# A change to a kernel

A Trainium2 kernel in raw Bass. Each change is traced through the code before it is run; then its result is given, and at the end why.

## The kernel

This version passes the check below. Parts that the changes do not touch are left out, as marked.

~~~python
from contextlib import ExitStack
import numpy as np
import concourse.bass as bass
from concourse import mybir
F32 = mybir.dt.float32
F16 = mybir.dt.float16
BF16 = mybir.dt.bfloat16
I32 = mybir.dt.int32
U32 = mybir.dt.uint32
ALU = mybir.AluOpType
ACT = mybir.ActivationFunctionType
AX = mybir.AxisListType
P = 128
EPS = 1e-5
def at_least(eng, sem, count):
    if isinstance(count, int) and count <= 0:
        return
    eng.wait_ge(sem, count)
def lm_tower(nc, x, table, proj, Wq, bq, Wk, bk, Wv, bv, Wg, bg, We, be, W1, b1, W2, b2, Wp, bp, gamma, beta, out):
    B, S = x.shape
    VOCAB, RANK = table.shape
    D = proj.shape[0]
    G, E = We.shape[0], We.shape[2]
    H = W1.shape[3]
    NT = B * S // P
    TOKENS = NT * P
    CB = S // P
    DR = D - P
    D1 = D + 1
    R1 = RANK + 1
    EX = G * E
    K = 2
    HC = H // P
    C = 1 + G
    SLOTS = 4
    ROUNDS = -(-(K * TOKENS // P + EX - 1) // SLOTS)
    ST = ROUNDS * SLOTS
    STP = ST + 2 * SLOTS
    OWN = 20
    EARLY = (B - 2) * CB
    FULL = K * TOKENS // P // SLOTS
    assert (CB, RANK, K) == (2, 64, 2) and HC * P == H and S == CB * P
    ROW = 200
    x_rows = nc.dram_tensor("x_rows", [TOKENS, ROW], F32).ap()
    y_rows = nc.dram_tensor("y_rows", [K * TOKENS + SLOTS * P, D], F32).ap()
    with ExitStack() as ctx:
        def sb(name, shape, dt=F32):
            return ctx.enter_context(nc.sbuf_tensor(name, shape, dt))
        def sem(name):
            return ctx.enter_context(nc.semaphore(name))
        diff = sb("diff", [P, P])
        ident = sb("ident", [P, P])
        before = sb("before", [P, P], BF16)
        ones = sb("ones", [P, P], BF16)
# ... lines 55 to 67 left out
        PT = sb("PT", [P, CB, D])
# ... lines 69 to 74 left out
        M1T = sb("M1T", [P, R1])
        M2 = sb("M2", [P, D])
        gate_m = sb("gate_m", [P, C, 4])
        gate_r = sb("gate_r", [DR, C, 4])
# ... lines 79 to 90 left out
        lh = sb("lh", [P, 2, CB, R1])
        lT = sb("lT", [P, 2, CB * P])
        gram = sb("gram", [P, 2, R1])
        gv = sb("gv", [P, 2, D])
        bb = sb("bb", [P, 2, D])
        x2 = sb("x2", [P, NT, ROW])
        x2T_m = sb("x2T_m", [P, 2, CB * P])
        x2T_r = sb("x2T_r", [DR, 2, CB * P])
        stats = sb("stats", [P, 2, CB, 6])
        mv = sb("mv", [P, 3, CB, 2])
# ... lines 101 to 106 left out
        hot_own = sem("hot_own")
        lg_read, experts_counted, experts_mm, tokens_known = (sem(n) for n in (
            "lg_read", "experts_counted", "experts_mm", "tokens_known"))
        lx = sb("lx", [P, NT * C, 4])
        r4 = sb("r4", [P, NT * C])
# ... lines 112 to 122 left out
        both = sb("both", [P, NT, EX], BF16)
        wg_ = sb("wg_", [P, NT, G])
        wk = sb("wk", [P, K, NT])
        total = sb("total", [P, EX, NT])
        upto = sb("upto", [P, EX, NT])
        count_i = sb("count_i", [P, 2, EX], I32)
        tiles_e = sb("tiles_e", [P, EX])
        end_e = sb("end_e", [P, EX])
        unit = sb("unit", [P, EX])
        base_e = sb("base_e", [P, EX])
        run_i = sb("run_i", [P, 2, SLOTS - 1], I32)
        run = sb("run", [P, SLOTS - 1])
        run_end = sb("run_end", [P, SLOTS - 1])
        run_step = sb("run_step", [P, SLOTS - 1])
        skipped = sb("skipped", [P, SLOTS - 1])
        tile_of = sb("tile_of", [P, 1])
        beyond = sb("beyond", [P, SLOTS - 1, K * NT])
        moved = sb("moved", [P, K * NT])
        step_of = sb("step_of", [P, K * NT])
        past = sb("past", [P, EX])
        expert_f = sb("expert_f", [P, 1])
        expert = sb("expert", [1, STP], I32)
        tiles_used = sb("tiles_used", [1, 1], I32)
        place = sb("place", [P, NT, EX])
        placed = sb("placed", [P, K, NT, EX])
        slot_f = sb("slot_f", [P, K * NT])
        slot_i = sb("slot_i", [P, K * NT], I32)
        slot_t = sb("slot_t", [P, 2, K * NT], I32)
        slot_p = sb("slot_p", [P, 2, K * NT])
        inv = sb("inv", [P, 4, ST])
        token_of = sb("token_of", [P, STP], I32)
        dest_of = sb("dest_of", [P, ST], I32)
        mixw = sb("mixw", [P, NT, D + EX + 1])
        wsel = sb("wsel", [P, NT, EX])
        token_i = [sb(f"token_i{u}", [P, 1], I32) for u in range(SLOTS)]
        dest_i = [sb(f"dest_i{u}", [P, 1], I32) for u in range(SLOTS)]
        xg = [sb(f"xg{u}", [P, ROW]) for u in range(SLOTS)]
        xs_m = [sb(f"xs_m{u}", [P, P]) for u in range(2)]
        xs_r = [sb(f"xs_r{u}", [DR + 1, P]) for u in range(2)]
        W1_m = [sb(f"W1_m{u}", [P, H]) for u in range(SLOTS)]
        W1_r = [sb(f"W1_r{u}", [DR + 1, H]) for u in range(SLOTS)]
        W2_s = [sb(f"W2_s{u}", [P, HC, D]) for u in range(SLOTS)]
        hT = [sb(f"hT{u}", [P, H]) for u in range(2)]
        yo = [sb(f"yo{u}", [P, D]) for u in range(SLOTS)]
        ys = sb("ys", [P, K, NT, D])
        room = ys[:, 0, :, :].rearrange("p i d -> p (i d)").bitcast(F16)
        hot_lane = room[:, 0:K * NT * P].rearrange("p (m l) -> p m l", l=P)
        hot_tile = room[:, K * NT * P:K * NT * (P + ST)].rearrange("p (m t) -> p m t", t=ST)
        mixT_m = sb("mixT_m", [P, 2, P])
        mixT_r = sb("mixT_r", [DR + EX + 1, 2, P])
        nm = sb("nm", [P, CB])
        idle = sb("idle", [P, 8])
        fin = ys[:, 0, :, :]
        pA = [ctx.enter_context(nc.psum_tensor(f"pA{u}", [P, 1024], F32)) for u in range(2)]
        pX = [ctx.enter_context(nc.psum_tensor(f"pX{u}", [P, 512], F32)) for u in range(2)]
        pY = [ctx.enter_context(nc.psum_tensor(f"pY{u}", [P, 512], F32)) for u in range(2)]
        ps_low = pA[0][:, 0:P]
        ps_lg = pA[0][:, P:P + NT * C * 4]
        ps_hc = pA[0][:, 512:512 + CB * D].rearrange("p (c d) -> p c d", c=CB)
        ps_lT = pA[1][0:R1, 0:CB * P]
        ps_x2m, ps_x2r = pA[1][:, 512:512 + CB * P], pA[1][0:DR, 512 + CB * P:1024]
        ps_g = pX[0][0:R1, 0:R1]
        ps_v = pX[0][0:R1, P:P + D]
        ps_b = pY[0][0:R1, 0:D]
        ps_o = pY[1][:, 0:CB * D].rearrange("p (c d) -> p c d", c=CB)
        ps_pr = pA[1][:, 0:D]
        ps_mean = pA[1][0:D // 2, 512:512 + RANK]
        ps_w = [ps[0:D // 2, 0:2 * D].rearrange("p (b n) -> p b n", b=2) for ps in (pX[0], pY[0], pY[1])]
        ps_m2 = pY[1][0:RANK, 0:D]
        ps_kq = pY[0][0:D // 2, 0:4 * RANK].rearrange("p (m a r) -> p m a r", m=2, a=2)
        ps_m1 = pY[1][0:R1, 0:R1]
        ps_2m, ps_2r = pY[0][:, D:D + EX], pY[0][0:DR, D + EX:D + 2 * EX]
        ps_2p = pY[1][0:EX, 0:D]
        ps_rank = pX[0][:, 0:NT * EX].rearrange("p (i e) -> p i e", e=EX)
        ps_tot = pX[1][:, 0:NT * EX].rearrange("p (i e) -> p i e", e=EX)
        ps_inv = pY[0][:, 0:ST]
        ps_expert_row = pY[1][0:1, 0:P]
        ps_experts = pY[1][0:1, 0:STP]
        ps_y = [[pY[c][:, 0:D] for c in range(CB)]] + [[pA[u][:, 512 * c:512 * c + D] for c in range(CB)] for u in range(2)]
        ids_in = sem("ids_in")
        gathered = [sem(f"gathered{b}") for b in range(B)]
        proj_in, vkq_in, gate_in, tail_in, b2_in, b2p_in = (sem(n) for n in (
            "proj_in", "vkq_in", "gate_in", "tail_in", "b2_in", "b2p_in"))
        consts, idle_set = sem("consts"), sem("idle_set")
        dve_done = sem("dve_done")
        masks = sem("masks")
        zeros, PT_done = sem("zeros"), sem("PT_done")
        projT_mm, projT_ev, mean_mm, PcT_done, Pc_done = (sem(n) for n in (
            "projT_mm", "projT_ev", "mean_mm", "PcT_done", "Pc_done"))
        vkqT_mm, vkqT_ev, M2_mm, M2_ev, kq_mm, kq_ev, M1_mm, M1_ev, kq_bias = (sem(n) for n in (
            "vkqT_mm", "vkqT_ev", "M2_mm", "M2_ev", "kq_mm", "kq_ev", "M1_mm", "M1_ev", "kq_bias"))
        b2T_mm, b2T_ev, b2p_mm, b2p_ev = (sem(n) for n in ("b2T_mm", "b2T_ev", "b2p_mm", "b2p_ev"))
        low_mm, low_ev = sem("low_mm"), sem("low_ev")
        h_mm, h_read, l_done = sem("h_mm"), sem("h_read"), sem("l_done")
        var12, sd12 = sem("var12"), sem("sd12")
        lT_mm, lT_ev = sem("lT_mm"), sem("lT_ev")
        gram_mm, gram_ev = sem("gram_mm"), sem("gram_ev")
        gv_mm, gv_ev = sem("gv_mm"), sem("gv_ev")
        bb_mm, bb_ev = sem("bb_mm"), sem("bb_ev")
        att_mm, h2_ev, x2_done = sem("att_mm"), sem("h2_ev"), sem("x2_done")
        x2_out = sem("x2_out")
        x2T_mm, x2T_ev = sem("x2T_mm"), sem("x2T_ev")
        logits = sem("logits")
        lg_ready, lg_exp = sem("lg_ready"), sem("lg_exp")
        picked, counted = sem("picked"), sem("counted")
        hot, hot_t, inv_mm, routed, pool_done, slots_known, ends_known, experts_known, proj_twice = (sem(n) for n in (
            "hot", "hot_t", "inv_mm", "routed", "pool_done", "slots_known", "ends_known", "experts_known", "proj_twice"))
        resid = sem("resid")
        token_copied, dest_copied, pool_passed = sem("token_copied"), sem("dest_copied"), sem("pool_passed")
        tok_in = [sem(f"tok_in{u}") for u in range(SLOTS)]
        w_in = [sem(f"w_in{u}") for u in range(SLOTS)]
        sent = [sem(f"sent{u}") for u in range(SLOTS)]
        xs_mm, xs_ev, up_mm, gelu_done, down_mm, y_ev = (sem(n) for n in (
# ... lines 236 to 248 left out
        STEPS = B + 3
        def stage(s, off):
            return 0 <= s - off < B
        def norms(s):
            return slice(0 if stage(s, 0) else 1, 2 if stage(s, 2) else 1)
        def tiles_in_use(eng):
            eng.wait_ge(experts_known, 1)
            return eng.value_load(tiles_used[0:1, 0:1], min_val=FULL * SLOTS, max_val=ST)
        block = ctx.enter_context(nc.Block())
        @block.sync
        def _(sp):
            with nc.allow_non_contiguous_dma(reason="small weights and ids"):
                sp.dma_start(ids[:, :].rearrange("p (b c) -> p b c", c=CB),
                             x.rearrange("b (p c) -> p b c", c=CB)).then_inc(ids_in, 16)
# ... lines 263 to 267 left out
                sp.wait_ge(zeros, 1)
                sp.dma_start(M2[RANK:R1, :], bv.rearrange("(a d) -> a d", a=1)).then_inc(vkq_in, 16)
                we = We.rearrange("g d e -> d g e")
                sp.dma_start(gate_m[:, 0, :], Wg[0:P, :]).then_inc(gate_in, 16)
                sp.dma_start(gate_r[:, 0, :], Wg[P:D, :]).then_inc(gate_in, 16)
                sp.dma_start(gate_m[:, 1:C, :], we[0:P]).then_inc(gate_in, 16)
                sp.dma_start(gate_r[:, 1:C, :], we[P:D]).then_inc(gate_in, 16)
                sp.dma_start(gate_b[:, 0, :], bg.partition_broadcast(P)).then_inc(gate_in, 16)
                sp.dma_start(gate_b[:, 1:C, :], be.partition_broadcast(P)).then_inc(gate_in, 16)
                sp.dma_start(b2_s[:, :], b2.rearrange("g e d -> (g e) d")).then_inc(b2_in, 16)
                sp.dma_start(Wp_m[:, :], Wp[0:P, :]).then_inc(b2_in, 16)
# ... lines 279 to 282 left out
            for b in range(B):
                sp.wait_ge(x2_done, b + 1)
                sp.dma_start(x_store[:, CB * b:CB * b + CB, :], x2[:, CB * b:CB * b + CB, :]).then_inc(x2_out, 16)
            sp.wait_ge(b2p_ev, 1)
            sp.dma_start(Wp_r[DR:DR + EX, :], b2p[:, :]).then_inc(b2p_in, 16)
            sp.wait_ge(experts_known, 1)
            def load(t, u):
                e = sp.value_load(expert[0:1, bass.ds(t, 1)], min_val=0, max_val=EX - 1)
                sp.dma_start(W1_m[u][:, :], W1_e[bass.ds(e, 1), 0:P, :].rearrange("a d h -> (a d) h")).then_inc(w_in[u], 16)
                sp.dma_start(W1_r[u][0:DR, :], W1_e[bass.ds(e, 1), P:D, :].rearrange("a d h -> (a d) h")).then_inc(w_in[u], 16)
                sp.dma_start(W1_r[u][DR:DR + 1, :], b1_e[bass.ds(e, 1), :]).then_inc(w_in[u], 16)
                sp.dma_start(W2_s[u][:, :, :].rearrange("p j d -> p (j d)"), W2_e[bass.ds(e, 1)].rearrange("a p n -> (a p) n")).then_inc(w_in[u], 16)
# ... lines 295 to 298 left out
            def body(t, u):
                v = (u + SLOTS - 1) % SLOTS
                sp.wait_ge(down_mm, t)
                new = sp.value_load(expert[0:1, bass.ds(t + SLOTS - 1, 1)], min_val=0, max_val=EX - 1)
                old = sp.value_load(expert[0:1, bass.ds(t - 1, 1)], min_val=0, max_val=EX - 1)
                with sp.If(new != old):
                    load(t + SLOTS - 1, v)
                with sp.Else():
                    sp.sem_inc(w_in[v], 64)
# ... lines 308 to 328 left out
        def _(pool):
            iota = dict(allow_small_or_imprecise_dtypes=True)
            pool.iota(diff[:, :], [[1, P]], base=0, channel_multiplier=-1, **iota).then_inc(consts, 1)
            pool.iota(step_i[:, 0:1], [[0, 1]], base=0, channel_multiplier=1).then_inc(consts, 1)
# ... lines 333 to 343 left out
            pool.wait_ge(tail_in, 48)
            pool.wait_ge(x2_done, B)
            pool.tensor_tensor(h2[:, :, :], h2[:, :, :], bet[:, :].unsqueeze(1).to_broadcast([P, NT, D]),
                               ALU.add).then_inc(resid, 1)
# ... lines 348 to 351 left out
            def linked(ins):
                steps[0] += 1
                ins.then_inc(pool_done, 1)
                pool.wait_ge(pool_done, steps[0])
# ... lines 356 to 363 left out
            while width:
                into = past[:, 0:width] if width > 1 else expert_f[:, :]
                linked(pool.tensor_tensor(into, past[:, 0:width], past[:, width:2 * width], ALU.add))
                width //= 2
            pool.tensor_scalar(expert_f[:, :], expert_f[:, :], float(EX - 1), None, ALU.min).then_inc(experts_counted, 1)
            pool.wait_ge(steps_known, 1)
            rows = row_id[:, :, :].rearrange("p k i -> p (k i)")
# ... lines 371 to 375 left out
            def gather(t, u):
                pool.tensor_copy(token_i[u][:, :], token_of[:, bass.ds(t, 1)]).then_inc(token_copied, 1)
                pool.wait_ge(token_copied, t + 1)
                pool.sem_inc(pool_passed, 1)
                pool.indirect_dma_start(xg[u][:, :], None, x_rows, bass.IndirectOffsetOnAxis(
                    ap=token_i[u][:, :].bitcast(U32), axis=0)).then_inc(tok_in[u], 16)
            for t in range(SLOTS + 1):
                at_least(pool, xs_mm, t - SLOTS + 1)
                gather(t, t % SLOTS)
            pool.wait_ge(routed, 1)
            def body(t, u, i):
                pool.wait_ge(xs_mm, t + 2)
                gather(t + SLOTS + 1, (u + 1) % SLOTS)
                at_least(pool, sent[u], 16 * i)
                pool.tensor_copy(dest_i[u][:, :], dest_of[:, bass.ds(t, 1)]).then_inc(dest_copied, 1)
                pool.wait_ge(dest_copied, t + 1)
                pool.wait_ge(y_ev, t + 1)
                pool.sem_inc(pool_passed, 1)
                pool.indirect_dma_start(y_rows, bass.IndirectOffsetOnAxis(
                    ap=dest_i[u][:, :].bitcast(U32), axis=0), yo[u][:, :], None).then_inc(sent[u], 16)
            for u in range(SLOTS):
                body(u, u, 0)
            with pool.Fori(1, FULL) as i:
                for u in range(SLOTS):
                    body(i * SLOTS + u, u, i)
            used = tiles_in_use(pool)
            with pool.Fori(FULL, ROUNDS) as i:
                for u in range(SLOTS):
                    with pool.If(used > i * SLOTS + u):
                        body(i * SLOTS + u, u, i)
            for u in range(SLOTS):
                pool.wait_ge(sent[u], (used + (SLOTS - 1 - u)) // SLOTS * 16)
                pool.wait_ge(tok_in[u], (used + (2 * SLOTS - u)) // SLOTS * 16)
            pool.sem_inc(moe_done, 1)
            for b in range(B - 1):
                tiles = slice(CB * b, CB * b + CB)
                pool.wait_ge(z_done, CB * b + CB)
                pool.tensor_tensor(fin[:, tiles, :], fin[:, tiles, :], gam[:, :].unsqueeze(1).to_broadcast([P, CB, D]),
                                   ALU.mult).then_inc(gam_done, 1)
                pool.wait_ge(gam_done, b + 1)
                pool.tensor_tensor(fin[:, tiles, :], fin[:, tiles, :], h2[:, tiles, :], ALU.add).then_inc(fin_done, 1)
        @block.scalar
        def _(act):
            def copy(dst, src, s=None):
                ins = nc.scalar.activation(dst, src, ACT.Copy)
                if s is not None:
                    ins.then_inc(s, 1)
            loads = [0]
            def load_table(function):
                loads[0] += 1
                nc.scalar.activation(idle[:, loads[0]:loads[0] + 1], idle[:, 0:1], function)
            def exponentials(lo, hi):
                act.wait_ge(lg_ready, 1 if lo == 0 else 2)
                nc.scalar.activation(lg[:, C * lo:C * hi, :], lx[:, C * lo:C * hi, :], ACT.Exp).then_inc(lg_exp, 1)
            act.wait_ge(projT_mm, 1)
            act.wait_ge(zeros, 1)
            copy(projT[:, :].rearrange("q (p a) -> q a p", a=2), ps_pr.rearrange("q (a p) -> q a p", a=2), projT_ev)
            act.wait_ge(projT_ev, 1)
            for c in range(CB):
                rows = slice(c * RANK, (c + 1) * RANK)
                copy(PT[rows, c, :], projT[rows, :], PT_done)
            act.wait_ge(idle_set, 1)
            load_table(ACT.Sqrt)
            def low_turned(b):
                act.wait_ge(low_mm, b + 1)
                copy(lowT[:, b, :], ps_low, low_ev)
            low_turned(0)
            for s in range(STEPS):
                if s == 0:
                    for m in range(3):
                        act.wait_ge(vkqT_mm, m + 1)
                        copy(vkqT[:, m, :, :], ps_w[m], vkqT_ev)
                if stage(s, 3):
                    b = s - 3
                    act.wait_ge(x2T_mm, b + 1)
                    at_least(act, logits, b - 1)
                    copy(x2T_m[:, b % 2, :], ps_x2m)
                    copy(x2T_r[:, b % 2, :], ps_x2r, x2T_ev)
                if stage(s, 2):
                    b = s - 2
                    act.wait_ge(att_mm, b + 1)
                    copy(h2[:, CB * b:CB * b + CB, :], ps_o, h2_ev)
                if stage(s, 1):
                    b = s - 1
                    act.wait_ge(gram_mm, b + 1)
                    at_least(act, gv_mm, b - 1)
                    copy(gram[0:R1, b % 2, :], ps_g, gram_ev)
                    act.wait_ge(lT_mm, b + 1)
                    at_least(act, att_mm, b - 1)
                    copy(lT[0:R1, b % 2, :], ps_lT, lT_ev)
                if s == 1:
                    act.wait_ge(M2_mm, 1)
                    copy(M2[0:RANK, :].rearrange("q (p a) -> q a p", a=2), ps_m2.rearrange("q (a p) -> q a p", a=2), M2_ev)
                    act.wait_ge(kq_mm, 1)
                    copy(kq[:, :, :, 0:RANK], ps_kq, kq_ev)
                if s == B + 1:
                    exponentials(0, EARLY)
                    load_table(ACT.Sqrt)
                if stage(s, 0) or stage(s, 2):
                    act.wait_ge(var12, s + 1)
                    ns = norms(s)
                    nc.scalar.activation(sd[:, ns, :], ve[:, ns, :], ACT.Sqrt).then_inc(sd12, 1)
                if s == B + 1:
                    load_table(ACT.Exp)
                if stage(s, 1):
                    b = s - 1
                    act.wait_ge(gv_mm, b + 1)
                    at_least(act, bb_mm, b - 1)
                    copy(gv[0:R1, b % 2, :], ps_v, gv_ev)
                if stage(s, -1):
                    low_turned(s + 1)
                if s == 1:
                    act.wait_ge(M1_mm, 1)
                    nc.scalar.activation(M1T[0:R1, :], ps_m1, ACT.Copy, scale=float(D) ** -0.5).then_inc(M1_ev, 1)
                if stage(s, 1):
                    b = s - 1
                    act.wait_ge(bb_mm, b + 1)
                    at_least(act, att_mm, b - 1)
                    copy(bb[0:R1, b % 2, :], ps_b, bb_ev)
                if s == B:
                    load_table(ACT.Exp)
            act.wait_ge(b2T_mm, 1)
            copy(b2T_m[:, :], ps_2m)
            copy(b2T_r[:, :], ps_2r, b2T_ev)
            exponentials(EARLY, NT)
            load_table(ACT.Gelu)
            act.wait_ge(b2p_mm, 1)
            copy(b2p[:, :], ps_2p, b2p_ev)
            act.wait_ge(experts_mm, 1)
            copy(expert[:, :], ps_experts)
            copy(tiles_used[:, :], end_e[0:1, EX - 1:EX], experts_known)
            def body(t, u):
                v = u % 2
                act.wait_ge(up_mm, t + 1)
                at_least(act, down_mm, t - 1)
                nc.scalar.activation(hT[v][:, :], pA[v][:, 0:H], ACT.Gelu).then_inc(gelu_done, 1)
            for u in range(SLOTS):
                body(u, u)
            with act.Fori(1, FULL) as i:
                for u in range(SLOTS):
                    body(i * SLOTS + u, u)
            used = tiles_in_use(act)
            with act.Fori(FULL, ROUNDS) as i:
                for u in range(SLOTS):
                    with act.If(used > i * SLOTS + u):
                        body(i * SLOTS + u, u)
            load_table(ACT.Sqrt)
            def scaled(i):
                act.wait_ge(ys_in[i // CB], 16)
                nc.scalar.activation(ys[:, 0, i, :], ys[:, 0, i, :], ACT.Copy, scale=wk[:, 0, i:i + 1]).then_inc(y1w, 1)
            def turned_mix(j):
                act.wait_ge(mixT_mm, j + 1)
                at_least(act, proj_mm, j - 1)
                copy(mixT_m[:, j % 2, :], pX[j % 2][:, 0:P])
                copy(mixT_r[:, j % 2, :], pX[j % 2][0:DR + EX + 1, P:2 * P], mixT_ev)
            for i in range(CB):
                scaled(i)
            for i in range(CB):
                scaled(CB + i)
                turned_mix(i)
            for i in range(CB):
                scaled(2 * CB + i)
                turned_mix(CB + i)
            for b in range(B):
                act.wait_ge(var3, b + 1)
                nc.scalar.activation(sd[:, 2, :], ve[:, 2, :], ACT.Sqrt).then_inc(sd3, 1)
                if b + 3 < B:
# ... lines 543 to 553 left out
        def _(dve):
            made = [0]
            def link(ins):
                made[0] += 1
                ins.then_inc(dve_done, 1)
                dve.wait_ge(dve_done, made[0])
            for buffer in (PcT, PT, M1T, M2, lT, gram, gv, bb):
                ins = nc.vector.memset(buffer[:], 0.0)
            ins.then_inc(zeros, 1)
# ... lines 563 to 565 left out
            nc.vector.memset(idle[:, :], 1.0).then_inc(idle_set, 1)
            nc.vector.memset(x2[:, :, D:ROW], 1.0)
            nc.vector.memset(mixw[:, :, D + EX:D + EX + 1], 1.0)
            nc.vector.memset(mean_w[:, :], 1.0 / D)
            link(nc.vector.memset(lh[:, :, :, RANK:R1], 1.0))
            nc.vector.memset(carry[:, :, 0:1], 0.0)
            dve.wait_ge(consts, 1)
            nc.vector.tensor_scalar(ident[:, :], diff[:, :], 0.0, None, ALU.is_equal).then_inc(masks, 1)
            dve.wait_ge(proj_in, 16)
            nc.vector.tensor_copy(proj_s[:, :, 1, :], proj_s[:, :, 0, :]).then_inc(proj_twice, 1)
# ... lines 576 to 595 left out
            def root_input(n, ready):
                nc.vector.tensor_scalar(ve[:, n, :], mv[:, n, :, 1], EPS, 0.25, ALU.add, ALU.mult).then_inc(ready, 1)
            def newton(n):
                link(nc.vector.tensor_tensor(tn[:, n, :], rs[:, n, :], ve[:, n, :], ALU.mult))
                return nc.vector.tensor_tensor(tn[:, n, :], tn[:, n, :], sd[:, n, :], ALU.add)
            def inverse_root(n, root, count):
                dve.wait_ge(root, count)
                link(nc.vector.reciprocal(rs[:, n, :], sd[:, n, :]))
                link(newton(n))
                link(nc.vector.reciprocal(rs[:, n, :], tn[:, n, :]))
            V = nc.vector
            def exponents(lo, hi, n):
                rows = slice(C * lo, C * hi)
                N = C * (hi - lo)
                lg_v = lg[:, rows, :].rearrange("p (i c) e -> p i (c e)", c=C)
                dve.wait_ge(logits, hi // CB)
                V.tensor_tensor(lg_v, ps_lg[:, 4 * C * lo:4 * C * hi].rearrange("p (i n) -> p i n", n=4 * C),
                                gate_b[:, :, :].rearrange("p c e -> p (c e)").unsqueeze(1).to_broadcast([P, hi - lo, 4 * C]),
                                ALU.add).then_inc(lg_read, 1)
                dve.wait_ge(lg_read, n)
                link(V.tensor_reduce(r4[:, rows], lg[:, rows, :], AX.X, ALU.max))
                V.tensor_tensor(lx[:, rows, :], lg[:, rows, :], r4[:, rows].unsqueeze(2).to_broadcast([P, N, 4]),
                                ALU.subtract).then_inc(lg_ready, 1)
            def probabilities(lo, hi, n):
                rows = slice(C * lo, C * hi)
                N = C * (hi - lo)
                dve.wait_ge(lg_exp, n)
                link(V.tensor_reduce(r4[:, rows], lg[:, rows, :], AX.X, ALU.add))
                link(V.reciprocal(r4[:, rows], r4[:, rows]))
                link(V.tensor_tensor(pr_v[:, rows, :], lg[:, rows, :], r4[:, rows].unsqueeze(2).to_broadcast([P, N, 4]),
                                     ALU.mult))
            def top(chosen, best, prob, n, keys, kbest):
                link(V.tensor_reduce(best, prob, AX.X, ALU.max))
                link(V.tensor_tensor(chosen, prob, best.unsqueeze(2).to_broadcast([P, n, 4]), ALU.is_equal))
                link(V.tensor_tensor(keys, chosen, rank4[:, :].unsqueeze(1).to_broadcast([P, n, 4]), ALU.mult))
                link(V.tensor_reduce(kbest, keys, AX.X, ALU.max))
                return V.tensor_tensor(chosen, keys, kbest.unsqueeze(2).to_broadcast([P, n, 4]), ALU.is_equal)
            def pick(lo, hi):
                rows, tiles, n = slice(C * lo, C * hi), slice(lo, hi), hi - lo
                link(top(first_v[:, rows, :], pmax_v[:, rows], pr_v[:, rows, :], C * n, key[:, rows, :], kmax[:, rows]))
                link(V.scalar_tensor_tensor(out=pg2[:, tiles, :], in0=first[:, tiles, 0, :], scalar=-4.0,
                                            in1=pr[:, tiles, 0, :], op0=ALU.mult, op1=ALU.add))
                link(top(second[:, tiles, :], gmax2[:, tiles], pg2[:, tiles, :], n, key[:, 0:n, :], kmax[:, 0:n]))
                for k, group in enumerate((first[:, tiles, 0, :], second[:, tiles, :])):
                    ins = V.tensor_tensor(sel[:, k, tiles, :].rearrange("p i (g e) -> p i g e", g=G),
                                          group.unsqueeze(3).to_broadcast([P, n, G, E]), first[:, tiles, 1:C, :], ALU.mult)
                link(ins)
                return V.tensor_tensor(both[:, tiles, :], sel[:, 0, tiles, :], sel[:, 1, tiles, :], ALU.add)
            for s in range(STEPS):
                if stage(s, 0):
                    dve.wait_ge(h_mm, s + 1)
                    for c in range(CB):
# ... lines 648 to 650 left out
                if s == B + 1:
                    dve.wait_ge(gate_in, 96)
                    dve.wait_ge(consts, 9)
                    exponents(0, EARLY, 1)
                if stage(s, 2):
                    b = s - 2
                    dve.wait_ge(h2_ev, b + 1)
                    for c in range(CB):
                        ins = V.bn_stats(stats[:, 1, c, :], h2[:, CB * b + c, :])
                    link(ins)
                if stage(s, 0) or stage(s, 2):
                    ns = norms(s)
                    for n in range(ns.start, ns.stop):
# ... lines 664 to 667 left out
                    if s == B + 1:
                        probabilities(0, EARLY, 1)
                    inverse_root(ns, sd12, s + 1)
                if stage(s, 0):
                    b = s
                    at_least(dve, lT_mm, b - 1)
                    for c in range(CB):
                        ins = V.tensor_scalar(lh[:, b % 2, c, 0:RANK], emb[:, CB * b + c, :], rs[:, 0, c:c + 1], None, ALU.mult)
                    ins.then_inc(l_done, 1)
                if stage(s, 2):
                    b = s - 2
                    for c in range(CB):
                        ins = V.tensor_scalar(x2[:, CB * b + c, 0:D], h2[:, CB * b + c, :], mv[:, 1, c, 0:1],
                                              rs[:, 1, c:c + 1], ALU.subtract, ALU.mult)
                    ins.then_inc(x2_done, 1)
            pick(0, EARLY)
            exponents(EARLY, NT, 2)
            probabilities(EARLY, NT, 2)
            pick(EARLY, NT).then_inc(picked, 1)
            dve.wait_ge(counted, 1)
            link(V.tensor_copy(total[:, :, :], ps_tot.rearrange("p i e -> p e i")))
# ... lines 689 to 714 left out
            def hot_lanes(ms):
                for m in ms:
                    V.tensor_scalar(hot_lane[:, m, :], lane[:, :], slot_p[:, 1, m:m + 1], None, ALU.is_equal).then_inc(hot, 1)
# ... lines 718 to 733 left out
            HALF = OWN // 2
# ... lines 735 to 764 left out
            def turned(t, v):
                dve.wait_ge(xs_mm, t + 1)
                at_least(dve, up_mm, t - 1)
                V.tensor_copy(xs_m[v][:, :], pX[v][:, 0:P])
                V.tensor_copy(xs_r[v][:, :], pX[v][0:DR + 1, P:2 * P]).then_inc(xs_ev, 1)
            turned(0, 0)
            turned(1, 1)
            def body(t, u, i):
                v = u % 2
                turned(t + 2, v)
                dve.wait_ge(down_mm, t + 1)
                at_least(dve, sent[u], 16 * i)
                V.tensor_copy(yo[u][:, :], pY[v][:, 0:D]).then_inc(y_ev, 1)
            for u in range(SLOTS):
# ... lines 779 to 788 left out
            def mix(i):
                dve.wait_ge(y1w, i + 1)
                V.scalar_tensor_tensor(out=mixw[:, i, 0:D], in0=ys[:, 1, i, :], scalar=wk[:, 1, i:i + 1],
                                       in1=ys[:, 0, i, :], op0=ALU.mult, op1=ALU.add).then_inc(mix_done, 1)
# ... lines 793 to 822 left out
        def _(pe):
            def two(out_ap, m_l, m_r, r_l, r_r):
                pe.matmul(out_ap, m_l, r_l, start=True, stop=False)
                return pe.matmul(out_ap, m_r, r_r, start=False, stop=True)
            pe.wait_ge(masks, 2)
            half = ident[0:D // 2, 0:D // 2]
            pe.wait_ge(proj_twice, 1)
            for a in range(2):
                mm = pe.transpose(ps_pr[:, a * D // 2:(a + 1) * D // 2],
                                  proj_s[:, a, :, :].rearrange("p c r -> p (c r)"), half)
            mm.then_inc(projT_mm, 1)
            for a in range(2):
                mm = pe.matmul(ps_mean, mean_w[:, :], proj_s[:, a, 0, :], start=(a == 0), stop=(a == 1))
            mm.then_inc(mean_mm, 1)
            def turn_weights():
                pe.wait_ge(vkq_in, 96)
                pe.wait_ge(PcT_done, 1)
                for m in range(3):
                    for c in range(2):
                        for a in range(2):
                            mm = pe.transpose(ps_w[m][:, c, a * D // 2:(a + 1) * D // 2], vkq[:, m, a, c:D:2], half)
                    mm.then_inc(vkqT_mm, 1)
            def halves(out_ap, lhsT, rhs):
                for c in range(2):
                    mm = pe.matmul(out_ap, lhsT(c), rhs(c), start=(c == 0), stop=(c == 1))
                return mm
            def products_of_weights():
                pe.wait_ge(Pc_done, 1)
                pe.wait_ge(vkqT_ev, 3)
                halves(ps_m2, lambda c: Pc[:, c, :], lambda c: vkqT[:, 0, c, :]).then_inc(M2_mm, 1)
                for m in range(2):
                    for a in range(2):
                        mm = halves(ps_kq[:, m, a, :], lambda c: vkqT[:, 1 + m, c, a * D // 2:(a + 1) * D // 2],
                                    lambda c: Pc[:, c, :])
                mm.then_inc(kq_mm, 1)
            def low_turn(b):
                pe.wait_ge(gathered[b], 16 * CB)
                at_least(pe, low_ev, b)
                pe.transpose(ps_low, emb[:, CB * b:CB * b + CB, :].rearrange("p c r -> p (c r)"),
                             ident[:, :]).then_inc(low_mm, 1)
            def token_logits(b, c):
                i = CB * b + c
                return two(ps_lg[:, i * 4 * C:(i + 1) * 4 * C], x2T_m[:, b % 2, c * P:(c + 1) * P],
                           x2T_r[:, b % 2, c * P:(c + 1) * P],
                           gate_m[:, :, :].rearrange("p c e -> p (c e)"), gate_r[:, :, :].rearrange("p c e -> p (c e)"))
            low_turn(0)
            for s in range(STEPS):
                if stage(s, 0):
                    b = s
                    pe.wait_ge(low_ev, b + 1)
                    if b == 0:
                        pe.wait_ge(PcT_done, 1)
                    at_least(pe, h_read, b)
                    pe.matmul(ps_hc, lowT[:, b, :], PcT[:, :, :], start=True, stop=True).then_inc(h_mm, 1)
                if s == 0:
                    turn_weights()
                if s == 2:
                    pe.wait_ge(PT_done, CB)
                for c in range(CB):
                    if stage(s, 2):
                        b = s - 2
                        if c == 0:
                            pe.wait_ge(bb_ev, b + 1)
                            pe.wait_ge(lT_ev, b + 1)
                            at_least(pe, h2_ev, b)
                        pe.matmul(ps_o[:, c, :], lowT[:, b, :], PT[:, c, :], start=True, stop=False)
                        mm = pe.matmul(ps_o[:, c, :], lT[:, b % 2, c * P:(c + 1) * P], bb[:, b % 2, :], start=False, stop=True)
                        if c == CB - 1:
                            mm.then_inc(att_mm, 1)
                    if c == 0 and stage(s, 3):
                        b = s - 3
                        pe.wait_ge(x2_done, b + 1)
                        at_least(pe, x2T_ev, b)
                        for t in range(CB):
                            pe.transpose(ps_x2m[:, t * P:(t + 1) * P], x2[:, CB * b + t, 0:P], ident[:, :])
                            mm = pe.transpose(ps_x2r[:, t * P:(t + 1) * P], x2[:, CB * b + t, P:D], ident[:, :])
                        mm.then_inc(x2T_mm, 1)
                if stage(s, 1):
                    b = s - 1
                    q = b % 2
                    if b == 0:
                        pe.wait_ge(vkqT_ev, 1)
                    pe.wait_ge(l_done, b + 1)
                    at_least(pe, gram_ev, b)
                    at_least(pe, gv_ev, b)
                    for c in range(CB):
                        mm = pe.matmul(ps_g, lh[:, q, c, :], lh[:, q, c, :], start=(c == 0), stop=(c == CB - 1))
                    mm.then_inc(gram_mm, 1)
                    at_least(pe, lT_ev, b)
                    for c in range(CB):
                        mm = pe.transpose(ps_lT[:, c * P:(c + 1) * P], lh[:, q, c, :], ident[:, :])
                    mm.then_inc(lT_mm, 1)
                if s == 1:
                    products_of_weights()
                if stage(s, 3):
                    b = s - 3
                    if b == 0:
                        pe.wait_ge(gate_in, 96)
                    pe.wait_ge(x2T_ev, b + 1)
                    pe.wait_ge(low_ev, min(s + 1, B))
                    if b == EARLY // CB:
                        pe.wait_ge(lg_read, 1)
                    token_logits(b, 0)
                if stage(s, 1):
                    b = s - 1
                    if b == 0:
                        pe.wait_ge(M2_ev, 1)
                    pe.wait_ge(gram_ev, b + 1)
                    pe.matmul(ps_v, gram[:, b % 2, :], M2[:, :], start=True, stop=True).then_inc(gv_mm, 1)
                if stage(s, 3):
                    token_logits(s - 3, 1).then_inc(logits, 1)
                if stage(s, -1):
                    low_turn(s + 1)
                if s == 1:
                    pe.wait_ge(kq_ev, 1)
                    pe.wait_ge(kq_bias, 1)
                    halves(ps_m1, lambda a: kq[:, 0, a, :], lambda a: kq[:, 1, a, :]).then_inc(M1_mm, 1)
                    pe.wait_ge(M1_ev, 1)
                if stage(s, 1):
                    b = s - 1
                    pe.wait_ge(gv_ev, b + 1)
                    pe.matmul(ps_b, M1T[:, :], gv[:, b % 2, :], start=True, stop=True).then_inc(bb_mm, 1)
            pe.wait_ge(b2_in, 48)
            pe.wait_ge(h2_ev, B)
            pe.transpose(ps_2m, b2_s[:, 0:P], ident[0:EX, 0:EX])
            pe.transpose(ps_2r, b2_s[:, P:D], ident[0:EX, 0:EX]).then_inc(b2T_mm, 1)
            pe.wait_ge(b2T_ev, 1)
            two(ps_2p, b2T_m[:, :], b2T_r[:, :], Wp_m[:, :], Wp_r[0:DR, :]).then_inc(b2p_mm, 1)
            pe.wait_ge(picked, 1)
            chosen = both[:, :, :].rearrange("p i e -> p (i e)")
            pe.matmul(ps_rank.rearrange("p i e -> p (i e)"), before[:, :], chosen, start=True, stop=True)
            pe.matmul(ps_tot.rearrange("p i e -> p (i e)"), ones[:, :], chosen, start=True, stop=True).then_inc(counted, 1)
            pe.wait_ge(b2p_ev, 1)
            pe.wait_ge(experts_counted, 1)
            pe.transpose(ps_expert_row, expert_f[:, :], ident[:, :]).then_inc(experts_mm, 1)
            for m in range(K * NT):
                pe.wait_ge(hot, m + 1)
                if m < OWN:
                    pe.wait_ge(hot_own, 2 * (m // (OWN // 2)) + 2)
                at_least(pe, hot_t, m + 1 - OWN)
                mm = pe.matmul(ps_inv, hot_lane[:, m, :], hot_tile[:, m, :], start=(m == 0), stop=(m == K * NT - 1))
            mm.then_inc(inv_mm, 1)
            def turn(t, u, loads):
                v = u % 2
                pe.wait_ge(tok_in[u], loads)
                at_least(pe, xs_ev, t - 1)
                pe.transpose(pX[v][:, 0:P], xg[u][:, 0:P], ident[:, :])
                pe.transpose(pX[v][0:DR + 1, P:2 * P], xg[u][:, P:D1], ident[:, :]).then_inc(xs_mm, 1)
            def up(t, u, loads):
                v = u % 2
                pe.wait_ge(xs_ev, t + 1)
                pe.wait_ge(w_in[u], loads)
                at_least(pe, gelu_done, t - 1)
                for j in range(HC):
                    mm = two(pA[v][:, j * P:(j + 1) * P], W1_m[u][:, j::HC], W1_r[u][:, j::HC], xs_m[v][:, :], xs_r[v][:, :])
                mm.then_inc(up_mm, 1)
            def down(t, u):
                v = u % 2
                pe.wait_ge(gelu_done, t + 1)
                at_least(pe, y_ev, t - 1)
                for j in range(HC):
                    mm = pe.matmul(pY[v][:, 0:D], hT[v][:, j * P:(j + 1) * P], W2_s[u][:, j, :],
                                   start=(j == 0), stop=(j == HC - 1))
                mm.then_inc(down_mm, 1)
            turn(0, 0, 16)
            up(0, 0, 64)
            turn(1, 1, 16)
            def next_up(t, u, i):
                up(t + 1, (u + 1) % SLOTS, 64 * (i + (2 if u == SLOTS - 1 else 1)))
            def next_turn(t, u, i):
                turn(t + 2, (u + 2) % SLOTS, 16 * (i + (2 if u >= SLOTS - 2 else 1)))
            def body(t, u, i):
                next_turn(t, u, i)
                next_up(t, u, i)
                down(t, u)
# ... lines 998 to 1010 left out
            for i in range(NT + 1):
                if i < NT:
                    pe.wait_ge(mix_done, i + 1)
                    at_least(pe, mixT_ev, i - 1)
                    pe.transpose(pX[i % 2][:, 0:P], mixw[:, i, 0:P], ident[:, :])
                    pe.transpose(pX[i % 2][0:DR + EX + 1, P:2 * P], mixw[:, i, P:D + EX + 1], ident[:, :]).then_inc(mixT_mm, 1)
                if i >= 1:
                    j = i - 1
# ... lines 1019 to 1021 left out
                    pe.wait_ge(mixT_ev, j + 1)
                    at_least(pe, z_done, CB * (j // CB - 2))
                    two(ps_y[j // CB % 3][j % CB], mixT_m[:, j % 2, :], mixT_r[:, j % 2, :], Wp_m[:, :], Wp_r[:, :]).then_inc(proj_mm, 1)
_INS = ["x", "L0_tok_embed_table", "L0_tok_proj_up", "L0_attn_Wq", "L0_attn_bq", "L0_attn_Wk", "L0_attn_bk", "L0_attn_Wv",
        "L0_attn_bv", "L0_ffn_Wg", "L0_ffn_bg", "L0_ffn_We", "L0_ffn_be", "L0_ffn_W1", "L0_ffn_b1", "L0_ffn_W2",
        "L0_ffn_b2", "L0_ffn_Wp", "L0_ffn_bp", "L0_ffn_gamma", "L0_ffn_beta"]
def kernel(**inputs):
    import concourse.bacc as _bacc
    from concourse.bass_utils import run_bass_kernel_spmd as _run
    nc = _bacc.Bacc("TRN2", target_bir_lowering=False, num_devices=1)
    arrays, args = {}, []
    for name in _INS:
        a = np.ascontiguousarray(inputs[name])
        arrays[f"in_{name}_dram"] = a
        args.append(nc.dram_tensor(f"in_{name}_dram", a.shape, mybir.dt.from_np(a.dtype), kind="ExternalInput").ap())
    shape = (*inputs["x"].shape, inputs["L0_tok_proj_up"].shape[0])
    out = nc.dram_tensor("out_0_dram", shape, F32, kind="ExternalOutput").ap()
# ... lines 1039 to 1042 left out
~~~

## The check

Each version is built for the chip and then run in the instruction-level simulator with its race detector on. The run must end, and the outputs must be finite and agree with the reference within bounds. A version can fail by a data race, a semaphore race, a deadlock, NaN or inf, wrong values, a read of memory that it has not written, or a refusal by the build. The simulator fills memory that was never written with NaN and refuses most reads of bytes that still belong to an earlier tile.

## Change 1, to the kernel above

~~~diff
--- before.py
+++ after.py
@@ -445,21 +445,25 @@
                     for m in range(3):
                         act.wait_ge(vkqT_mm, m + 1)
                         copy(vkqT[:, m, :, :], ps_w[m], vkqT_ev)
-                if stage(s, 3):
-                    b = s - 3
-                    act.wait_ge(x2T_mm, b + 1)
-                    at_least(act, logits, b - 1)
-                    copy(x2T_m[:, b % 2, :], ps_x2m)
-                    copy(x2T_r[:, b % 2, :], ps_x2r, x2T_ev)
                 if stage(s, 2):
                     b = s - 2
                     act.wait_ge(att_mm, b + 1)
                     copy(h2[:, CB * b:CB * b + CB, :], ps_o, h2_ev)
+                if stage(s, 3):
+                    act.wait_ge(x2T_mm, s - 2)
+                    at_least(act, logits, s - 4)
+                    copy(x2T_m[:, (s - 3) % 2, :], ps_x2m)
                 if stage(s, 1):
                     b = s - 1
                     act.wait_ge(gram_mm, b + 1)
                     at_least(act, gv_mm, b - 1)
                     copy(gram[0:R1, b % 2, :], ps_g, gram_ev)
+                if stage(s, 3):
+                    copy(x2T_r[:, (s - 3) % 2, :], ps_x2r, x2T_ev)
+                if stage(s, -1):
+                    low_turned(s + 1)
+                if stage(s, 1):
+                    b = s - 1
                     act.wait_ge(lT_mm, b + 1)
                     at_least(act, att_mm, b - 1)
                     copy(lT[0:R1, b % 2, :], ps_lT, lT_ev)
@@ -482,8 +486,6 @@
                     act.wait_ge(gv_mm, b + 1)
                     at_least(act, bb_mm, b - 1)
                     copy(gv[0:R1, b % 2, :], ps_v, gv_ev)
-                if stage(s, -1):
-                    low_turned(s + 1)
                 if s == 1:
                     act.wait_ge(M1_mm, 1)
                     nc.scalar.activation(M1T[0:R1, :], ps_m1, ACT.Copy, scale=float(D) ** -0.5).then_inc(M1_ev, 1)
@@ -878,25 +880,24 @@
                     turn_weights()
                 if s == 2:
                     pe.wait_ge(PT_done, CB)
-                for c in range(CB):
-                    if stage(s, 2):
-                        b = s - 2
-                        if c == 0:
-                            pe.wait_ge(bb_ev, b + 1)
-                            pe.wait_ge(lT_ev, b + 1)
-                            at_least(pe, h2_ev, b)
+                if stage(s, 2):
+                    b = s - 2
+                    q = b % 2
+                    pe.wait_ge(bb_ev, b + 1)
+                    pe.wait_ge(lT_ev, b + 1)
+                    at_least(pe, h2_ev, b)
+                    for c in range(CB):
                         pe.matmul(ps_o[:, c, :], lowT[:, b, :], PT[:, c, :], start=True, stop=False)
-                        mm = pe.matmul(ps_o[:, c, :], lT[:, b % 2, c * P:(c + 1) * P], bb[:, b % 2, :], start=False, stop=True)
-                        if c == CB - 1:
-                            mm.then_inc(att_mm, 1)
-                    if c == 0 and stage(s, 3):
-                        b = s - 3
-                        pe.wait_ge(x2_done, b + 1)
-                        at_least(pe, x2T_ev, b)
-                        for t in range(CB):
-                            pe.transpose(ps_x2m[:, t * P:(t + 1) * P], x2[:, CB * b + t, 0:P], ident[:, :])
-                            mm = pe.transpose(ps_x2r[:, t * P:(t + 1) * P], x2[:, CB * b + t, P:D], ident[:, :])
-                        mm.then_inc(x2T_mm, 1)
+                        mm = pe.matmul(ps_o[:, c, :], lT[:, q, c * P:(c + 1) * P], bb[:, q, :], start=False, stop=True)
+                    mm.then_inc(att_mm, 1)
+                if stage(s, 3):
+                    b = s - 3
+                    pe.wait_ge(x2_done, b + 1)
+                    at_least(pe, x2T_ev, b)
+                    for c in range(CB):
+                        pe.transpose(ps_x2m[:, c * P:(c + 1) * P], x2[:, CB * b + c, 0:P], ident[:, :])
+                        mm = pe.transpose(ps_x2r[:, c * P:(c + 1) * P], x2[:, CB * b + c, P:D], ident[:, :])
+                    mm.then_inc(x2T_mm, 1)
                 if stage(s, 1):
                     b = s - 1
                     q = b % 2
@@ -914,6 +915,14 @@
                     mm.then_inc(lT_mm, 1)
                 if s == 1:
                     products_of_weights()
+                if stage(s, -1):
+                    low_turn(s + 1)
+                if stage(s, 1):
+                    b = s - 1
+                    if b == 0:
+                        pe.wait_ge(M2_ev, 1)
+                    pe.wait_ge(gram_ev, b + 1)
+                    pe.matmul(ps_v, gram[:, b % 2, :], M2[:, :], start=True, stop=True).then_inc(gv_mm, 1)
                 if stage(s, 3):
                     b = s - 3
                     if b == 0:
@@ -922,17 +931,9 @@
                     pe.wait_ge(low_ev, min(s + 1, B))
                     if b == EARLY // CB:
                         pe.wait_ge(lg_read, 1)
-                    token_logits(b, 0)
-                if stage(s, 1):
-                    b = s - 1
-                    if b == 0:
-                        pe.wait_ge(M2_ev, 1)
-                    pe.wait_ge(gram_ev, b + 1)
-                    pe.matmul(ps_v, gram[:, b % 2, :], M2[:, :], start=True, stop=True).then_inc(gv_mm, 1)
-                if stage(s, 3):
-                    token_logits(s - 3, 1).then_inc(logits, 1)
-                if stage(s, -1):
-                    low_turn(s + 1)
+                    for c in range(CB):
+                        mm = token_logits(b, c)
+                    mm.then_inc(logits, 1)
                 if s == 1:
                     pe.wait_ge(kq_ev, 1)
                     pe.wait_ge(kq_bias, 1)
~~~

### Trace

**Step 1. Hunks in order.**
- ACT, top of a step: the `h2` copy (bank of `pY[1]`, `att_mm`, `h2_ev`) now precedes the `x2T_m` copy. The `x2T_m` and `x2T_r` copies (upper bank of `pA[1]`) are split around the `gram` copy (`pX[0]`). `low_turned(s + 1)` (`ps_low`, first bank of `pA[0]`, `low_mm`, `low_ev`) moves up, before the `lT` copy.
- ACT, later: the old `low_turned(s + 1)` after the `gv` copy is removed.
- PE: the loop over `c` with `ps_o` and the `ps_x2m`/`ps_x2r` transposes is unrolled into two blocks. All of `ps_o` now comes first, then `x2_done` and the transposes.
- PE: `low_turn(s + 1)` and the `ps_v` matmul move ahead of the logits block.
- PE: both `token_logits` calls are now adjacent. The later copies of `ps_v` and `low_turn` are removed.

**Step 2. The split x2T copies.** For b = s-3, the new `act.wait_ge(x2T_mm, s - 2)` equals b+1, and `at_least(act, logits, s - 4)` equals b-1. Buffer index `(s - 3) % 2` is b%2. At s=3 the values are 1, -1 and 0; at s=6 they are 4, 2 and 1. `x2T_ev` rides on the second copy, and ScalarE is strict FIFO, so the `x2T_m` copy precedes it in the queue. PE rewrites `ps_x2m` only after `at_least(pe, x2T_ev, b)`. Counts are unchanged.

**Step 3. Is attention still ordered?** PE waits `bb_ev` b+1, `lT_ev` b+1 and `h2_ev` b before `ps_o`, as it did at c=0. `q = b % 2` gives the same buffers, and the later stage(s,1) block sets its own `q`. `mm` after the loop is the c=1 accumulation, so `att_mm` gets one increment. The start/stop pairs for each `c` are adjacent; group c=1 begins after group c=0 ends. That closes.

**Step 4. Can step 1 deadlock?** With s=1, PE runs the `gram` matmuls, the `lT` transposes, `products_of_weights()` and then `low_turn(2)`, which waits `low_ev` 2. ACT gave that count from `low_turned(0)` before the loop and `low_turned(1)` at s=0. PE next waits `M2_ev`. ACT copies `gram`, runs `low_turned(2)` on `low_mm` 3 (already issued by PE), copies `lT`, then does `M2` and `kq`. PE proceeds to `ps_v`, and ACT later finds `gv_mm` 1. `products_of_weights()` waits `vkqT_ev` 3, given at s=0. No cycle appears.

**Step 5. A middle step, s=3.** PE: h matmul, `ps_o` for b=1, x2T transposes for b=0 after `x2_done` 1 (from DVE's previous step), gram and lT for b=2, `low_turn(4)` after `low_ev` 4, `ps_v` after `gram_ev` 3, logits after `x2T_ev` 1. ACT: h2 on `att_mm` 2, x2T_m on `x2T_mm` 1, gram, x2T_r, `low_turned(4)` on `low_mm` 5, lT. Each wait points to something issued earlier on the other engine. At s=B+1, the `lg_read` wait needs `exponents(0, EARLY, 1)`, whose `logits` count B-2 was reached at s=B. The step ends without a cycle.

**Step 6. The `pX[0]` bank.** `ps_g` and `ps_v` share it. `ps_v` is written after `pe.wait_ge(gram_ev, b + 1)`, so ACT's read of `ps_g` is over. The next `ps_g` write waits `gv_ev` b. No unordered pair here.

**Step 7. The first bank of `pA[0]`.** `ps_low = pA[0][:, 0:P]` and `ps_lg = pA[0][:, P:...]` start at columns 0 and 128, both in the same 512-column bank and over all 128 partitions. The Trainium skill's PSUM page says that a TensorE write and a ScalarE read in the same bank and quadrant at once collide even at disjoint columns, and that guarding must be by bank. What now orders a logits write against ACT's read of `ps_low`?

PE at s=3 does `low_turn(4)`, raising `low_mm` to 5. Then comes `ps_v`, then `pe.wait_ge(x2T_ev, 1)` and `pe.wait_ge(low_ev, min(s + 1, B))`, which is `low_ev >= 4`. Count 4 means `low_turned(3)`. The read of the transpose just issued, `low_turned(4)`, gives count 5. Formerly `low_turn(s + 1)` stood after both logits calls, so s+1 was the right count; now it is one short.

**Step 8. Does another wait cover the gap?** On ACT the order is `copy(x2T_r..., x2T_ev)` and then `low_turned(s + 1)`. `x2T_ev` is raised before the `ps_low` read, so waiting for it orders nothing after it; indeed it releases PE just as ACT turns to that read. `gram_ev` is earlier still. `gv_ev`, raised after the read, is waited on by PE only after the logits. `lT_ev` for this batch is waited on in the next step. In the reverse direction, ACT's copy needs only `low_mm` s+2, which PE raised before the logits. So `token_logits(0, 0)` and ACT's read of `ps_low` for batch 4 are unordered both ways and nearly simultaneous.

**Step 9. Does this step exist?** It needs s >= 3 and s+1 < B, so B >= 5. B itself is not printed. The loop `for m in range(K * NT)` with `if m < OWN` and `at_least(pe, hot_t, m + 1 - OWN)` implies K*NT > 20; with NT = 2B that is 4B > 20, so B >= 6. At B=6 the pair occurs at s=3 and s=4. At the last steps, s >= B-1, no further `low_turn` is issued and `low_ev >= B` covers everything.

**Step 10. Other readers of that bank.** DVE reads `ps_lg` in `exponents(0, EARLY, 1)` at s=B+1, when no low transposes remain, and PE waits `lg_read` before the next logits. `ps_hc` is at column 512, another bank. `low_turn(s + 1)` itself waits `low_ev` s+1 before overwriting. The columns of the two accesses in step 7 are disjoint, so values in the simulator would probably stay right; the fault is the bank conflict.

**Step 11. Weighing.** Deadlock, semaphore counts and operand legality close in steps 2 to 6. The surviving fault is the logits matmul on PE against ACT's copy of `ps_low` in the same `pA[0]` bank, first at s=3, with no semaphore between them and close timing. The forecast is a race report of the PSUM bank kind.

Verdict before the run: it fails with a data race (chance of passing: 7 in 100).

### Result

The version failed with a data race.

~~~text
PsumBankConflict: PSUM bank conflict (core 0): PE WRITE(pA0) and the earlier Activation READ(pA0) both use PSUM bank 0, partitions 0-31, and nothing orders them: the earlier instruction is Activation instruction #31 and engine PE is only synchronized with Activation instructions through #30.
Prior Instruction I-1554 : ACT Activation wait:S[low_mm]>=5 out=[dt.float32@lowT_set+512:[[1024, 128], [1, 128]]] in=[dt.float32@pA0_set:[[1024, 128], [1, 128]], 0, 1, 0] func=ActivationFunctionType.Copy  update:S[low_ev]++1
Current Instruction I-2907 :  PE Matmult wait:S[low_ev]>=4 out=[dt.float32@pA0_set+128:[[1024, 128], [1, 20]]] in=[dt.float32@gate_m_set:[[20, 128], [1, 20]], dt.float32@x2T_m_set:[[512, 128], [1, 128]]] start_tensor_calc=True stop_tensor_calc=False tile_size=(128, 128) tile_position=(0, 0) 
~~~

## Trying a fix

Step 7 found this: PE's logits write to `pA0` waits `low_ev>=4`, while Activation instruction #31, waiting `low_mm>=5`, reads `ps_low` and raises `low_ev` to 5. PE is synchronized only through #30. The wait must count s + 2, capped at B.

~~~diff
--- before.py
+++ after.py
@@ -929,5 +929,5 @@
                         pe.wait_ge(gate_in, 96)
                     pe.wait_ge(x2T_ev, b + 1)
-                    pe.wait_ge(low_ev, min(s + 1, B))
+                    pe.wait_ge(low_ev, min(s + 2, B))
                     if b == EARLY // CB:
                         pe.wait_ge(lg_read, 1)
~~~

Count s + 2 is raised by `low_turned(s + 1)`, so the `ps_low` read ends before the logits write. ACT reaches it through `att_mm`, `x2T_mm`, `gram_mm` and `low_mm`, all issued by PE before the new wait, so no cycle forms. The cap B matches the total. The other moved copies keep guarded banks; the left-out lines are the remaining risk, and a small one. Chance of passing: 95 in 100.

The patched version passed the check.

The run confirms that the raised count orders the logits writes after ACT's newest `ps_low` read and that no deadlock follows; the patched version was not run on a chip. The patch cures the fault and keeps every move of the change. It gives up the overlap of that read with the logits matmuls. Issuing `low_turn(s + 1)` after the logits again, with nothing else moved, would deadlock at s=1: PE would wait `M2_ev` before `ps_v`, while ACT would wait in `low_turned(2)` for `low_mm` 3, ahead of its `M2` copy. ACT's `low_turned(s + 1)` would have to go back behind the `M2` copy as well, which takes back part of the change.

## Why change 1 failed

The deciding rule, from the message and the PSUM page of the Trainium skill, is that two engines on one bank and quadrant need an order even at disjoint columns. In the kernel before the change, `low_turn(s + 1)` stood after both logits calls, so the old count covered every `ps_low` read then issued.

A chip could be harmed (not run): if the accesses overlap, the page gives `PSUM_COLLISION`, status 1004 and mostly wrong data for the reader.

The trace in hindsight. The forecast was right. Steps 7 and 8 decided it and hold: the first finds the count one short, the second that no other wait covers the gap. Step 9's "B >= 6" leans on reading `if m < OWN` as proof that K*NT exceeds 20, with B unprinted. The message shows that the read went to `lowT` + 512, which is batch 4, so B is at least 5. Its partition step of 1024 for `lowT`, at 128 columns per batch, points to B = 8 (the declaration of `lowT` is not printed), which agrees with step 9's bound. The write at `pA0` + 128 with 20 columns confirms tile 0 at s=3.

To carry over. When a producer is moved ahead of a wait whose count covered its consumer's earlier reads, recount that wait against the newest read now in flight, and do so for every view that shares the PSUM bank and quadrant, not only for overlapping columns.
